# A change to a kernel

A Trainium2 kernel in raw Bass. Each change is traced through the code before it is run; then its result is given, and at the end why.

## The inputs

From the reference program:

~~~python
kernel_name = 'mk_decoder_preln_d1_seqx_r4_30eed7'
~~~

The reference program's inputs, by name, type and shape:

~~~text
x: float32 [8, 256, 256]
ctx_1024: float32 [8, 256, 256]
L0_attn_w1: float32 [256, 256]
L0_attn_w2: float32 [256, 256]
L0_attn_w3: float32 [256, 256]
L0_attn_conv_w: float32 [256, 1, 3]
L0_attn_conv_b: float32 [256]
L0_attn_A_w: float32 [512, 256]
L0_attn_A_b: float32 [512]
L0_attn_B_w: float32 [512, 256]
L0_attn_B_b: float32 [512]
L0_attn_C_w: float32 [256, 512]
L0_attn_C_b: float32 [256]
L0_attn_D_w: float32 [256, 256]
L0_attn_D_b: float32 [256]
L0_attn_dl_w: float32 [512, 256]
L0_attn_dl_b: float32 [512]
L0_xattn_WQ: float32 [256, 256]
L0_xattn_bQ: float32 [256]
L0_xattn_WK: float32 [256, 256]
L0_xattn_bK: float32 [256]
L0_xattn_WV: float32 [256, 256]
L0_xattn_bV: float32 [256]
L0_xattn_WO: float32 [256, 256]
L0_xattn_bO: float32 [256]
L0_ffn_router_w: float32 [8, 256]
L0_ffn_w1: float32 [8, 256, 1024]
L0_ffn_w2: float32 [8, 1024, 256]
~~~

## The kernel

This version passes the check below. Parts that the changes do not touch are left out, as marked.

~~~python
from contextlib import ExitStack
import concourse.bass as bass
from concourse import mybir
F32 = mybir.dt.float32
F32R = mybir.dt.float32r
BF16 = mybir.dt.bfloat16
F16 = mybir.dt.float16
U32 = mybir.dt.uint32
ALU = mybir.AluOpType
ACT = mybir.ActivationFunctionType
AX = mybir.AxisListType
P = 128
B, L, D = 8, 256, 256
N = B * L
DC = D // P
NT = N // P
BLK = 512
TPB = BLK // P
# ... lines 19 to 21 left out
HEADS, HD = 16, 16
SCALE = 1.0 / HD ** 0.5
E, K, FF = 8, 2, 1024
FC = FF // P
CAP = int(1.25 * N * K / E) + 1
ST = 6
SP_ = -(-CAP // (ST * 4)) * 4
# ... lines 29 to 33 left out
NEG = -1e30
VP = 2 * HD
MIX = {}
# ... lines 37 to 53 left out
    def sb(name, shape, dt=F32):
        return ctx.enter_context(nc.sbuf_tensor(f"{prefix}_{name}", shape, dt))
# ... lines 56 to 58 left out
def ge(eng, sem, value):
    if value > 0:
        eng.wait_ge(sem, value)
class Chain:
    def __init__(self, eng, sem):
        self.eng, self.sem, self.n = eng, sem, 0
    def step(self, ins):
        self.n += 1
        ins.then_inc(self.sem, 1)
    def settled(self):
        self.eng.wait_ge(self.sem, self.n)
def split_product(pe, out, parts, first=True, last=True):
    n = 0
    for (lh, ll), (rh, rl) in parts:
        for a, b in ((lh, rh), (lh, rl), (ll, rh)):
            mm = pe.matmul(out, a, b, start=first and n == 0, stop=last and n == 3 * len(parts) - 1)
            n += 1
    return mm
def variance_and_mean(dve, own, ve_sem, st, mom, ve, s):
# ... lines 78 to 80 left out
    own.settled()
    own.step(dve.tensor_scalar(mom[:, 0, s], mom[:, 1, s], 0.5, None, ALU.mult))
    own.step(dve.scalar_tensor_tensor(mom[:, 2, s], mom[:, 2, s], 0.25, mom[:, 2, s], ALU.mult, ALU.mult))
    own.step(dve.tensor_scalar(mom[:, 3, s], mom[:, 3, s], 1.0 / D, EPS, ALU.mult, ALU.add))
    own.settled()
    dve.tensor_tensor(ve[:, s], mom[:, 2, s], mom[:, 3, s], ALU.add).then_inc(ve_sem, 1)
def constants(nc, ctx):
# ... lines 88 to 94 stand in the diff
    pool.memset(c["mhalf"][:, :], -0.5).then_inc(S["zero"], 1)
    pool.memset(c["ident"][:, :], 0.0).then_inc(S["zero"], 1)
    pool.wait_ge(S["zero"], 2)
    pool.affine_select(out=c["ident"][:, :], in_=c["ident"][:, :], compare_op=ALU.not_equal, fill=1.0, base=0,
                       pattern=[[-1, P]], channel_multiplier=1).then_inc(S["ident"], 1)
# ... lines 100 to 117 stand in the diff
HIGH_ORDER = ("w1", "dl_w", "A_w", "B_w", "D_w", "WQ", "w2")
LOW_VECTOR = ("w1", "dl_w", "A_w", "B_w", "D_w")
LOW_GPSIMD = ("WQ", "w2")
PAIRS = ("Q", "T", "D", "W1", "W2", "TC", "W3", "K", "V", "C", "TQ")
def mixer_and_projections(nc, sems, c, x_sb, bo, a, disp, qd, kd, vd):
    with ExitStack() as ctx:
        sb, pb = memory(ctx, nc, "m")
        S = sems["m"]
# ... lines 126 to 150 left out
        vf = sb("vf", [P, TPB, HEADS * VP])
        banks = [pb(f"bank{n}", [P, BLK]) for n in range(8)]
        def weights(name, k, m0, m):
            at, _, out = MIX[name]
            s = slice(at + k * out + m0, at + k * out + m0 + m)
            return wh[:, s], wl[:, s]
        def columns(name):
            at, kc, out = MIX[name]
# ... lines 159 to 172 left out
        def pair(i, name, n):
            return banks[4 + 2 * ((len(PAIRS) * i + PAIRS.index(name)) % 2) + n]
# ... lines 175 to 181 stand in the diff
            @block.sync
            def _(sp):
                def weight(name, sem):
                    at, kc, out = MIX[name]
                    src = a["L0_xattn_" + name] if name in ("WQ", "WK", "WV") else a["L0_attn_" + name]
                    sp.dma_start(stage[:, at:at + kc * out].rearrange("p (k o) -> p k o", k=kc),
                                 src.rearrange("(k p) o -> p k o", p=P)).then_inc(S[sem], 16)
# ... lines 189 to 193 left out
                def load_context(i):
                    ge(sp, S["cT"], DC * i)
                    sp.dma_start(cin[:, :, :], rows(a["ctx_1024"], i)).then_inc(S["c_in"], 16)
                def store(i, dst, sem, done):
                    sp.wait_ge(S[done], DC * (i + 1))
                    for e in range(2):
                        for n, part in enumerate((qkh, qkh, qkl) if dst is qd else (qkh, qkl, qkh)):
                            sp.dma_start(dst.rearrange("(k e s q) n -> e s q k n", k=DC, e=2, s=3)[e, n][:, :, i * BLK:(i + 1) * BLK],
                                         part[64 * e:64 * e + 64, :, :].bitcast(F32)).then_inc(S[sem], 16)
                def store_v(i):
                    sp.wait_ge(S["vf"], 2 * (i + 1))
                    sp.dma_start(vd[i * BLK:(i + 1) * BLK, :].rearrange("(t p) v -> p t v", p=P), vf[:, :, :]).then_inc(S["v_st"], 16)
                load_x(0)
                weight("w1", "in_w1")
                for dst, src in ((cw, a["L0_attn_conv_w"].rearrange("(k p) t -> p k t", p=P)), (cb, a["L0_attn_conv_b"])):
                    sp.dma_start(dst[:], src).then_inc(S["in_conv"], 16)
# ... lines 210 to 212 left out
                for dst, src in ((dlb, a["L0_attn_dl_b"]), (Ab, a["L0_attn_A_b"]), (Bb, a["L0_attn_B_b"]),
                                 (Cb, a["L0_attn_C_b"]), (Db, a["L0_attn_D_b"])):
                    sp.dma_start(dst[:], src).then_inc(S["in_bias"], 16)
# ... lines 216 to 225 left out
                for dst, src in ((bq, a["L0_xattn_bQ"]), (bk, a["L0_xattn_bK"]), (bv[:, 0:D], a["L0_xattn_bV"].to_broadcast([P, D])),
                                 (bv[:, D:2 * D], a["L0_xattn_bV"].to_broadcast([P, D])),
                                 (bo, a["L0_xattn_bO"].to_broadcast([P, D]))):
                    sp.dma_start(dst[:, :], src).then_inc(S["in_rest"], 16)
                for i in range(NBLK + 2):
# ... lines 231 to 237 left out
                    if i == 1:
                        sp.wait_ge(S["blank"], 1)
# ... lines 240 to 242 left out
                sp.wait_ge(S["q_st"], 96 * NBLK)
                sp.wait_ge(S["k_st"], 96 * NBLK)
                sp.wait_ge(S["v_st"], 16 * NBLK)
                sp.wait_ge(S["blanked"], 16 * E)
            @block.gpsimd
            def _(pool):
# ... lines 249 to 260 left out
                def low(name, out, src, high, high_sem, n, count):
                    pool.wait_ge(S[high_sem], count)
                    pool.tensor_tensor(out[:, n, :], src, high[:, n, :].bitcast(F32), ALU.subtract).then_inc(S[name], 1)
# ... lines 264 to 276 left out
                for i in range(NBLK + 2):
# ... lines 278 to 284 left out
                    if i == 0:
                        low_weights(("w2", "w3"))
                        power(3, ve1, rstd1, slice(2 * TPB, NT))
                        split_done(pool, "D_w")
# ... lines 289 to 295 stand in the diff
                    if now:
                        g_low(i, 1)
# ... lines 298 to 307 left out
            def _(act):
                def high_weights(names, sem):
                    first, last = columns(names[0]).start, columns(names[-1]).stop
                    act.wait_ge(S[sem[0]], sem[1])
                    act.activation(wh[:, first:last], stage[:, first:last], ACT.Copy).then_inc(S["wh"], 1)
                def normed(i):
                    act.wait_ge(S["off1"], 1 if i == 1 else 2)
                    ge(act, S["xT"], DC * i)
                    ge(act, S["qT"], DC * (i - 2))
                    for t in range(TPB):
                        n = TPB * i + t
                        act.activation(xn[:, t, :], tile(n), ACT.Identity, bias=off1[:, n:n + 1], scale=rstd1[:, n:n + 1])\
                            .then_inc(S["xn"], 1)
                def x_high(i):
                    for k in range(DC):
                        act.wait_ge(S["xT"], DC * i + k + 1)
                        ge(act, S["v"], 2 * (i - 1))
                        act.activation(xbh[:, k, :], pair(i - 1, "T", k)[:, :], ACT.Copy).then_inc(S["xh"], 1)
                def before_conv(i, m):
# ... lines 327 to 329 left out
                    src = pair(i - 1, "W1", m)[:, :]
                    act.activation(ypad[:, m, :, 1:L + 1], src.rearrange("p (b l) -> p b l", b=2), ACT.Copy)
                    act.activation(cv[:, m, :], src, ACT.Identity, bias=cb[:, m:m + 1], scale=cw[:, m, 1:2]).then_inc(S["tap"], 1)
# ... lines 333 to 336 left out
                def s_high(i, m):
# ... lines 338 to 340 left out
                    act.activation(sh[:, m, :], cv[:, m, :], ACT.Copy).then_inc(S["sh"], 1)
# ... lines 342 to 482 left out
            def _(pe):
                def turn(out, src, sem, each=None):
                    for k in range(DC):
                        for t in range(TPB):
                            if each and k == 0:
                                pe.wait_ge(S[each[0]], each[1] + t + 1)
                            mm = pe.transpose(out[k][:, t * P:(t + 1) * P], src[:, t, k * P:(k + 1) * P], c["ident"][:, :])
# ... lines 490 to 543 left out
                def w3(i):
# ... lines 545 to 548 left out
                    for n in range(2):
                        for j in range(2):
# ... lines 551 to 562 left out
                            mm = pe.matmul(out, *parts[-1], start=False, stop=True, skip_group_check=True)
# ... lines 564 to 571 left out
                def values(i):
                    ge(pe, S["x_out"], 2 * i)
                    pe.wait_ge(S["dx"], DC * (i + 1))
                    for n in range(2):
                        for j in range(2):
                            tok = slice((2 * n + j) * P, (2 * n + j + 1) * P)
                            mm = split_product(pe, pair(i, "V", n)[:, j * D:(j + 1) * D],
# ... lines 579 to 627 left out
            def _(dve):
# ... lines 629 to 685 left out
                    dve.scalar_tensor_tensor(e[:, n % 2, :], ring("A", m)[:, :], Ab[:, m:m + 1], e[:, n % 2, :],
                                             ALU.add, ALU.mult).then_inc(S["ring"], 1)
# ... lines 688 to 708 left out
                def summed(i, m):
# ... lines 710 to 714 left out
                    for b in range(2):
                        s = slice(b * L, (b + 1) * L)
                        src = pair(i, "C", m)[:, s]
# ... lines 718 to 723 left out
                def normed(i):
                    dve.wait_ge(S["rstd"], i + 4)
                    dve.wait_ge(S["xT"], DC * upto(i + 3))
                    for t in range(TPB):
                        n = TPB * i + t
                        dve.tensor_scalar(xn[:, t, :], tile(n), mom2[:, 0, n:n + 1], rstd2[:, n:n + 1],
                                          ALU.subtract, ALU.mult).then_inc(S["xn2"], 1)
# ... lines 731 to 738 left out
                def value(i, n):
# ... lines 740 to 743 left out
                    for s in range(2):
                        ins = dve.tensor_tensor(v_rows(n, s), v_heads(pair(i, "V", n), s), v_heads(bv, s), ALU.add)
# ... lines 746 to 848 left out
def attention_route_experts(nc, sems, c, x_sb, bo, wo_w, router_w, qd, kd, vd, md, disp, w1, w2, out):
    W1 = DC * FF
    W2 = FC * D
    HU = 2 * FC
    TU = 2 * DC
    FG = E * FC
    TOK, E0, DW, WS = D, D + 1, D + 2, D + 3
    GR = 2 * B
    NS = 3 * GR
# ... lines 858 to 864 stand in the diff
        A, S, R, F = sems["a"], sems["w"], sems["r"], sems["f"]
        x3 = sb("x3", [P, NT, XW])
        rw, wo = sb("rw", [P, DC, E]), sb("wo", [P, DC, D])
        st, mom = sb("st", [P, TPB, 6]), sb("mom", [P, 4, TPB])
        ve, rstd, off = sb("ve", [P, TPB]), sb("rstd", [P, TPB]), sb("off", [P, TPB])
        xt = sb("xt", [P, DC, BLK])
        m8, i8 = sb("m8", [P, TPB, 8]), sb("i8", [P, TPB, 8], U32)
        ef, hot = sb("ef", [P, K, TPB]), sb("hot", [P, K, TPB, E])
        both = sb("both", [P, NT, E], BF16)
        tmp, rank = sb("tmp", [P, K, TPB, E]), sb("rank", [P, K, TPB])
# ... lines 875 to 877 left out
        one, wr = sb("one", [P, TPB]), sb("wr", [P, TPB])
# ... lines 879 to 882 left out
        with ExitStack() as early:
            sba, pba = memory(early, nc, "a")
# ... lines 885 to 895 stand in the diff
        rows = [sb(f"rows{n}", [SP_, ST, XW]) for n in range(2)]
        ws, wm, to = sb("ws", [SP_, 2, ST]), sb("wm", [SP_, ST]), sb("to", [SP_, 3, ST], U32)
        xh = [sb(f"xh{n}", [P, DC, SLOTS], F32R) for n in range(2)]
        xl = [sb(f"xl{n}", [P, DC, SLOTS], F32R) for n in range(2)]
        th, v = sb("th", [P, 2, HALF]), sb("v", [P, 4, HALF])
        hh, hl = sb("hh", [P, 3, SLOTS], F32R), sb("hl", [P, 3, SLOTS], F32R)
# ... lines 902 to 908 stand in the diff
            return m[:, :].rearrange("p (k f) -> p k f", k=DC)[:, :, f * P:(f + 1) * P]
        def w2_piece(m, f):
            return m[:, f * D:(f + 1) * D]
        def half(n):
            return slice(n * HALF, (n + 1) * HALF)
        def due(t, offset):
            i, r = divmod(t - offset, 12)
            return i if r == 0 and 0 <= i < NBLK else None
# ... lines 917 to 919 left out
        with nc.Block(no_gpsimd_drain=True) as block:
            @block.sync
            def _(sp):
                def lay(g):
                    b, k = divmod(g, 2)
                    ge(sp, A["st"], 3 * (g - ITEMS + 1))
                    for m, src in ((q3[g % ITEMS], qd), (k3[g % ITEMS], kd)):
                        rows = src.rearrange("(k e s r p) n -> k e (s r) p n", k=DC, e=2, s=3, r=HD)
                        for e in range(2):
# ... lines 929 to 936 stand in the diff
                        sp.dma_start(q3[g % ITEMS][at:at + 2, :, :].bitcast(F32),
                                     md.rearrange("(g n e p) t -> g e n p t", n=2, e=2, p=4)[g, e]).then_inc(A[f"m_in{g % 2}"], 16)
                def values(b):
                    ge(sp, A["pv"], 6 * (b - 1))
                    sp.dma_start(v32[b % 2][:, :, :], vd[b * L:(b + 1) * L, :].rearrange("(t p) v -> p t v", p=P))\
# ... lines 942 to 954 left out
                def store_base(i):
                    sp.wait_ge(S["base"], i + 1)
# ... lines 957 to 959 left out
                sp.wait_ge(A["minus"], 2 * ITEMS)
# ... lines 961 to 963 left out
                sp.dma_start(rw[:, :, :], router_w.rearrange("(k p) e -> p k e", p=P)).then_inc(S["rw"], 16)
                for h in range(2):
                    for j in range(4):
                        at = 2 * HD * j + HD * h
                        src = wo_w.rearrange("(k h j v) d -> h j v k d", k=DC, h=2, j=4)[h, j]
                        sp.dma_start(wo[at:at + HD, :, :], src).then_inc(S["rw"], 16)
# ... lines 970 to 992 left out
            def _(pool):
                def with_bias(i):
                    m = x_sb[:, i * TPB * D:(i + 1) * TPB * D].rearrange("p (t d) -> p t d", d=D)
                    pool.tensor_tensor(m, m, bo[:, :].unsqueeze(1).to_broadcast([P, TPB, D]), ALU.add).then_inc(S["xb"], 1)
# ... lines 997 to 999 left out
                def base(i):
                    pool.wait_ge(S["x3"], TPB * (i + 1))
                    m = x_sb[:, i * TPB * D:(i + 1) * TPB * D].rearrange("p (t d) -> p t d", d=D)
                    pool.tensor_tensor(m, m, x3[:, i * TPB:(i + 1) * TPB, 0:D], ALU.add).then_inc(S["base"], 1)
                def scatter(i, n):
                    t, k = divmod(n, K)
                    t += i * TPB
                    if n == 0:
                        pool.wait_ge(S["tok"], 1)
                        pool.wait_ge(R["si"], i + 1)
                        pool.wait_ge(R["wr"], 3 * (i + 1))
                    pool.indirect_dma_start(
                        out=disp, out_offset=bass.IndirectOffsetOnAxis(ap=si[:, k, t:t + 1], axis=0),
                        in_=x3[:, t, :], in_offset=None,
                        bounds_check=E * SLOTS - 1, oob_is_err=False).then_inc(R["sent"], 16)
                def low_w1(e, f):
                    pool.wait_ge(F["w1h"], FC * e + f + 1)
                    pool.tensor_tensor(w1_piece(w1l, f), w1_piece(s1[e % 2], f), w1_piece(w1h, f).bitcast(F32), ALU.subtract)\
                        .then_inc(F["w1l"], 1)
# ... lines 1019 to 1032 left out
                        out=out, out_offset=bass.IndirectOffsetOnAxis(ap=to[:, e % 3, t:t + 1], axis=0),
                        in_=y[e % 2][:, t, :], in_offset=None, bounds_check=N + SLOTS - 1, oob_is_err=True,
                        compute_op=ALU.add).then_inc(F["added"], 16)
                for m in k3:
# ... lines 1037 to 1046 stand in the diff
                    with_bias(i)
                for t in range(END):
                    if due(t, BOTH) is not None:
# ... lines 1050 to 1057 stand in the diff
                low(0)
                for e in range(E):
                    for f in range(FC):
                        g = FC * e + f
# ... lines 1062 to 1067 left out
                for t in range(ST):
                    give(E - 1, t)
                pool.wait_ge(F["added"], 16 * ST * E)
            @block.scalar
            def _(act):
                def exps(n):
# ... lines 1074 to 1086 stand in the diff
                    act.wait_ge(S["xT"], 2 * i + j + 1)
                    ge(act, S["lg"], i)
                    act.activation(xt[:, :, j * L:(j + 1) * L], bank0[:, :].rearrange("p (k t) -> p k t", k=DC), ACT.Copy)\
                        .then_inc(S["xt"], 1)
                def ratio(i):
                    act.wait_ge(R["d"], i + 1)
                    ge(act, R["wr"], 3 * i)
                    act.activation(ex[:, :], d[:, :], ACT.Exp).then_inc(R["ex"], 1)
                def high_w1(e, f):
                    act.wait_ge(F[f"s1_{e % 2}"], 16 * (e // 2 + 1))
                    ge(act, F["h"], HU * (e - 1) + 2 * f + 2)
                    act.activation(w1_piece(w1h, f), w1_piece(s1[e % 2], f), ACT.Copy).then_inc(F["w1h"], 1)
                def turned(e, n):
                    f, k = divmod(n, DC)
                    act.wait_ge(F["T"], TU * e + n + 1)
                    ge(act, F["h"], HU * (e - 1))
                    act.activation(xh[e % 2][:, k, half(f)], tb[n % 2][:, 0:HALF], ACT.Copy).then_inc(F["xh"], 1)
# ... lines 1104 to 1107 left out
                def high(n):
# ... lines 1109 to 1111 left out
                    act.activation(hh[:, g % 3, half(u)], v[:, n % 4, :], ACT.Copy).then_inc(F["hh"], 1)
                def result(e, t):
                    if t < 2:
                        act.wait_ge(F["y"], 2 * e + 1)
                    else:
                        act.wait_ge(F["r"], FC * (e + 1))
                    act.wait_ge(F["ws"], e + 1)
# ... lines 1119 to 1140 stand in the diff
                    silu(n)
                for n in (0, 1):
                    high(n)
                for e in range(E):
                    for f in range(FC):
                        g = FC * e + f
# ... lines 1147 to 1151 left out
                        if e + 1 < E:
                            high_w1(e + 1, f)
                            if f in (3, 4):
                                turned(e + 1, 2 * (f - 3))
                                turned(e + 1, 2 * (f - 3) + 1)
                    for t in (0, 1, 4, 5):
                        result(e, t)
            @block.tensor
# ... lines 1160 to 1175 stand in the diff
                        pe.wait_ge(A[f"laid{g % ITEMS}"], LAID * (g // ITEMS + 1))
                    q, kx = q3[g % ITEMS], k3[g % ITEMS]
                    todo = [(p, e) for p in (range(4) if s == 0 else (2 * s - 2, 2 * s - 1)) for e in range(2)]
                    for n, (p, e) in enumerate(todo):
                        rows, keys = slice(64 * e, 64 * e + 3 * HD), P if s == 0 else L
                        tok = slice(0, P) if s == 0 else slice(P, L)
                        at = e * 4 * P + (p if s == 0 else p % 2) * keys
                        mm = pe.matmul(sbank[:, at:at + keys], q[rows, p, tok], kx[rows, p, 0:keys], start=False,
# ... lines 1184 to 1198 stand in the diff
                        pe.wait_ge(A[f"m_in{g % 2}"], 32 * (g // 2 + 1))
                    q, kx = q3[g % ITEMS], k3[g % ITEMS]
                    for p, e in heads(g, s):
                        rows = slice(64 * e, 64 * e + 3 * HD + 2)
                        tok = slice(P, L) if s == 2 else slice(0, L)
                        key = slice(P, L) if s == 2 else slice(0, P)
                        w = P if s == 2 else L
                        at = e * 4 * P + (p if s == 2 else p % 2) * w
                        mm = pe.matmul(tbank[:, at:at + w], kx[rows, p, key], q[rows, p, tok], start=False, stop=True,
                                       skip_group_check=True)
                    mm.then_inc(A["st"], 1)
                def weigh(n):
                    g, s = divmod(n, 3)
                    b, k = divmod(g, 2)
                    pe.wait_ge(A["exp"], n + 1)
# ... lines 1214 to 1245 stand in the diff
                    pe.wait_ge(A["o"], 2 * b + 2)
                    if b % 2 == 0:
# ... lines 1248 to 1250 left out
                    for t in range(2):
                        for k in range(DC):
                            at = (b % 2) * L + t * P
                            mm = pe.matmul(bank0[:, t * D:(t + 1) * D], ot[:, k, at:at + P], wo[:, k, :],
                                           start=k == 0, stop=k == DC - 1)
                    mm.then_inc(S["y"], 1)
                def x3_turn(i, j):
# ... lines 1258 to 1262 left out
                    for k in range(DC):
                        for t in range(2):
                            mm = pe.transpose(bank0[:, k * L + t * P:k * L + (t + 1) * P],
                                              x3[:, TPB * i + 2 * j + t, k * P:(k + 1) * P], c["ident"][:, :])
# ... lines 1267 to 1273 stand in the diff
                        for k in range(DC):
                            mm = pe.matmul(lb[:, t * E:(t + 1) * E], xt[:, k, t * P:(t + 1) * P], rw[:, k, :],
                                           start=k == 0, stop=k == DC - 1)
# ... lines 1277 to 1283 stand in the diff
                        t0 = max(n + 1 - TPB * i, 0)
                        pe.matmul(own[:, t0:TPB, :], c["onesb"][:, :],
                                  both[:, n, :].unsqueeze(1).to_broadcast([P, TPB - t0, E]),
                                  start=n == 0, stop=False, skip_group_check=True)
                    pe.matmul(own, c["before"][:, :], both[:, TPB * i:TPB * (i + 1), :], start=False, stop=True,
                              skip_group_check=True).then_inc(R["rb"], 1)
                def turn(e, n):
# ... lines 1291 to 1294 left out
                    for t in range(3):
                        mm = pe.transpose(tb[n % 2][:, t * SP_:(t + 1) * SP_], rows[e % 2][:, 3 * f + t, k * P:(k + 1) * P],
                                          c["ident"][0:SP_, 0:SP_])
                    mm.then_inc(F["T"], 1)
# ... lines 1299 to 1311 left out
                def result(g):
# ... lines 1313 to 1316 left out
                    for t in range(ST):
# ... lines 1318 to 1323 left out
                        for a, b in ((hh, w2h), (hh, w2l), (hl, w2h)):
                            mm = pe.matmul(eb[t // 2][0:SP_, (t % 2) * D:(t % 2 + 1) * D], a[:, g % 3, s], w2_piece(b, f),
                                           start=f == 0 and t % 2 == 0 and n == 0, stop=f == FC - 1 and n == 2,
                                           skip_group_check=True)
                            n += 1
                        if f == FC - 1 and t in (1, 3):
                            mm.then_inc(F["y"], 1)
# ... lines 1331 to 1336 stand in the diff
                        if due(t, TURN + j) is not None:
                            x3_turn(due(t, TURN + j), j)
                    if due(t, LOGITS) is not None:
# ... lines 1340 to 1355 stand in the diff
                    turn(0, n)
                hidden(0)
                for e in range(E):
                    for f in range(FC):
                        g = FC * e + f
# ... lines 1361 to 1367 left out
            def _(dve):
                own = Chain(dve, R["step"])
                step, settled = own.step, own.settled
                def maxima(u):
# ... lines 1372 to 1394 stand in the diff
                    dve.wait_ge(S["y"], b + 1)
                    m = x_sb[:, 2 * b * D:(2 * b + 2) * D]
# ... lines 1397 to 1403 left out
                def offset(i):
                    dve.wait_ge(S["rstd"], i + 1)
                    dve.scalar_tensor_tensor(off[:, :], mom[:, 0, :], -1.0, rstd[:, :], ALU.mult, ALU.mult).then_inc(S["off"], 1)
                def choose(i):
# ... lines 1408 to 1412 left out
                    for t in range(TPB):
                        dve.max_index(i8[:, t, :], m8[:, t, :], lb[:, t * E:(t + 1) * E]).then_inc(R["i8"], 1)
                    ge(dve, R["ex"], i)
                    dve.tensor_tensor(d[:, :], m8[:, :, 1], m8[:, :, 0], ALU.subtract).then_inc(R["d"], 1)
                    dve.wait_ge(R["i8"], TPB * (i + 1))
# ... lines 1418 to 1423 left out
                    dve.tensor_tensor(both[:, mine, :], hot[:, 0, :, :], hot[:, 1, :, :], ALU.add).then_inc(R["both"], 1)
                    dve.tensor_copy(x3[:, mine, E0], ef[:, 0, :]).then_inc(R["wr"], 1)
                    dve.wait_ge(R["ex"], i + 1)
# ... lines 1427 to 1430 left out
                    dve.tensor_tensor(x3[:, mine, WS], ex[:, :], wr[:, :], ALU.mult).then_inc(R["wr"], 1)
                    dve.wait_ge(R["wr"], 3 * i + 2)
                    dve.tensor_tensor(x3[:, mine, DW], wr[:, :], x3[:, mine, WS], ALU.subtract).then_inc(R["wr"], 1)
                def place(i):
                    mine = slice(TPB * i, TPB * (i + 1))
                    dve.wait_ge(R["rb"], i + 1)
                    counts = rb.rearrange("p (t e) -> p t e", t=TPB)
                    dve.tensor_tensor(tmp[:, :, :, :], counts.unsqueeze(1).to_broadcast([P, K, TPB, E]), hot[:, :, :, :],
                                      ALU.mult).then_inc(R["tmp"], 1)
                    dve.wait_ge(R["tmp"], i + 1)
                    step(dve.tensor_reduce(rank[:, :, :], tmp[:, :, :, :], AX.X, ALU.add))
                    settled()
                    step(dve.tensor_scalar(far[:, :, :], rank[:, :, :], float(CAP), float(FAR), ALU.is_ge, ALU.mult))
                    step(dve.scalar_tensor_tensor(at_[:, :, :], ef[:, :, :], float(SLOTS), rank[:, :, :], ALU.mult, ALU.add))
                    settled()
                    dve.tensor_tensor(si[:, :, mine], at_[:, :, :], far[:, :, :], ALU.add).then_inc(R["si"], 1)
                def split_w2(e, f):
                    dve.wait_ge(F[f"s2_{e % 2}"], 16 * (e // 2 + 1))
                    ge(dve, F["r"], FC * (e - 1) + f + 1)
                    step(dve.tensor_copy(w2_piece(w2h, f), w2_piece(s2[e % 2], f)))
                    settled()
                    dve.tensor_tensor(w2_piece(w2l, f), w2_piece(s2[e % 2], f), w2_piece(w2h, f).bitcast(F32), ALU.subtract)\
                        .then_inc(F["w2l"], 1)
# ... lines 1454 to 1462 left out
                def turned(e, n):
                    f, k = divmod(n, DC)
                    dve.wait_ge(F["xh"], TU * e + n + 1)
                    dve.tensor_tensor(xl[e % 2][:, k, half(f)], tb[n % 2][:, 0:HALF], xh[e % 2][:, k, half(f)].bitcast(F32),
                                      ALU.subtract).then_inc(F["xl"], 1)
                def gate(n):
# ... lines 1469 to 1472 left out
                    dve.scalar_tensor_tensor(v[:, n % 4, :], th[:, n % 2, :], 1.0, hb[n % 3][:, 0:HALF],
                                             ALU.add, ALU.mult).then_inc(F["v"], 1)
# ... lines 1475 to 1479 left out
                def result(e, t):
                    dve.wait_ge(F["y"], 2 * e + 2)
                    ge(dve, F["added"], 16 * ST * (e - 1))
                    dve.tensor_scalar(y[e % 2][:, t, :], eb[1][0:SP_, (t % 2) * D:(t % 2 + 1) * D], ws[:, e % 2, t:t + 1], None, ALU.mult)\
                        .then_inc(F["y_dve"], 1)
                for t in range(-LEAD, END):
# ... lines 1486 to 1493 stand in the diff
                        x2(batch_due(t))
                    if due(t, NORM) is not None:
# ... lines 1496 to 1505 stand in the diff
                gate(0)
                gate(1)
                low(0)
                for e in range(E):
                    for f in range(FC):
                        g = FC * e + f
# ... lines 1512 to 1526 left out
def build(nc, a, out):
    with ExitStack() as ctx:
        sems = {phase: Sems(ctx, nc, phase) for phase in "mawrf"}
        sb, _ = memory(ctx, nc, "g")
# ... lines 1531 to 1534 left out
        md = nc.dram_tensor("md", (2 * B * K * 8, L), F32).ap()
# ... lines 1536 to 1539 left out
        attention_route_experts(nc, sems, c, x_sb, bo, a["L0_xattn_WO"], a["L0_ffn_router_w"], qd, kd, vd, md, disp,
# ... lines 1541 to 1577 left out
~~~

## The check

Each version is built for the chip and then run in the instruction-level simulator with its race detector on. The run must end, and the outputs must be finite and agree with the reference within bounds. A version can fail by a data race, a semaphore race, a deadlock, NaN or inf, wrong values, a read of memory that it has not written, or a refusal by the build. The simulator fills memory that was never written with NaN and refuses most reads of bytes that still belong to an earlier tile.

## Change 1, to the kernel above

~~~diff
--- before.py
+++ after.py
@@ -88,7 +88,7 @@
     sb, _ = memory(ctx, nc, "c")
     return {
         "ident": sb("ident", [P, P]), "identb": sb("identb", [P, P], BF16), "identr": sb("identr", [P, P], F32R),
-        "mask": sb("mask", [P, P], BF16), "before": sb("before", [P, P], BF16), "onesb": sb("onesb", [P, P], BF16),
+        "later": sb("later", [P, 2, 2, P], BF16), "laterT": sb("laterT", [P, 2, 2, P], BF16), "before": sb("before", [P, P], BF16), "onesb": sb("onesb", [P, P], BF16),
         "blank": sb("blank", [SP_, ST, XW]), "mhalf": sb("mhalf", [P, NT]), "iota": sb("iota", [P, E]),
     }
 def first_constants(pool, S, c):
@@ -100,18 +100,22 @@
 def other_constants(pool, S, c):
     pool.memset(c["blank"][:, :, :], 0.0).then_inc(S["zero"], 1)
     pool.memset(c["identb"][:, :], 0.0).then_inc(S["zero"], 1)
-    pool.memset(c["mask"][:, :], 0.0).then_inc(S["zero"], 1)
+    pool.memset(c["later"][:, :, :, :], 0.0).then_inc(S["zero"], 1)
+    pool.memset(c["laterT"][:, :, :, :], 0.0).then_inc(S["zero"], 1)
     pool.memset(c["onesb"][:, :], 1.0).then_inc(S["zero"], 1)
     pool.memset(c["before"][:, :], 1.0).then_inc(S["zero"], 1)
     for e in range(E):
         pool.memset(c["iota"][:, e:e + 1], float(e)).then_inc(S["zero"], 1)
-    pool.wait_ge(S["zero"], 7 + E)
+    pool.wait_ge(S["zero"], 8 + E)
     pool.iota(c["blank"][:, :, D:D + 1].bitcast(U32), [[1, ST], [1, 1]], base=N, channel_multiplier=ST)\
         .then_inc(S["blank"], 1)
     pool.affine_select(out=c["identb"][:, :], in_=c["identb"][:, :], compare_op=ALU.not_equal, fill=1.0, base=0,
                        pattern=[[-1, P]], channel_multiplier=1).then_inc(S["constant"], 1)
-    pool.affine_select(out=c["mask"][:, :], in_=c["mask"][:, :], compare_op=ALU.is_ge, fill=NEG,
-                       base=0, pattern=[[-1, P]], channel_multiplier=1).then_inc(S["constant"], 1)
+    for e in range(2):
+        pool.affine_select(out=c["later"][:, e, :, :], in_=c["later"][:, e, :, :], compare_op=ALU.is_ge, fill=NEG,
+                           base=P // 2 * e, pattern=[[-P // 2, 2], [1, P]], channel_multiplier=-1).then_inc(S["constant"], 1)
+        pool.affine_select(out=c["laterT"][:, e, :, :], in_=c["laterT"][:, e, :, :], compare_op=ALU.is_ge, fill=NEG,
+                           base=-P // 2 * e, pattern=[[P // 2, 2], [-1, P]], channel_multiplier=1).then_inc(S["constant"], 1)
     pool.affine_select(out=c["before"][:, :], in_=c["before"][:, :], compare_op=ALU.is_ge,
                        fill=0.0, base=-1, pattern=[[1, P]], channel_multiplier=-1).then_inc(S["constant"], 1)
 RING = {"dl": (0, 2, 5, 8), "A": (1, 3, 6, 9), "B": (4, 7, 10, 11)}
@@ -175,7 +179,7 @@
         def upto(i):
             return min(i, NBLK)
         def v_rows(n, s):
-            return vf[:, 2 * n:2 * n + 2, :].rearrange("p t (k j q v) -> p (t k) j q v", k=DC, j=4, q=4)[:, :, :, 3 * s, :]
+            return vf[:, 2 * n:2 * n + 2, :].rearrange("p t (k j q v) -> p (t k) j q v", k=DC, j=4, q=4)[:, :, :, 2 * s, :]
         def v_heads(m, s):
             return m[:, :].rearrange("p (k s j v) -> p k s j v", s=2, j=4, v=HD)[:, :, s, :, :]
         with nc.Block() as block:
@@ -289,7 +293,7 @@
                     if now:
                         g_low(i, 0)
                     if i == 0:
-                        pool.memset(vf[:, :, :], 0.0).then_inc(S["vzero"], 1)
+                        pool.memset(vf[:, :, :], 1.0).then_inc(S["vzero"], 1)
                     if last and now:
                         z_low(i - 1, 0)
                         z_low(i - 1, 1)
@@ -858,7 +862,7 @@
     LEAD = 7
     ITEMS = 4
     LAID = 16 * 4
-    PROJECT, BOTH, NORM, TURN, LOGITS, RANKS, SEND = 8, 14, 16, 17, 21, 24, 25
+    PROJECT, BOTH, NORM, TURN, LOGITS, RANKS, SEND = 8, 14, 16, 18, 22, 24, 26
     END = 12 * (NBLK - 1) + SEND + TPB * K
     with ExitStack() as ctx:
         sb, pb = memory(ctx, nc, "w")
@@ -885,11 +889,12 @@
             q3 = [sba(f"q3_{n}", [P, 4, L], F32R) for n in range(ITEMS)]
             k3 = [sba(f"k3_{n}", [P, 4, L], F32R) for n in range(ITEMS)]
             v32 = [sba(f"v32_{n}", [P, 2, HEADS * VP]) for n in range(2)]
-            ones = sba("ones", [P, 2, VP])
-            nm = [sba(f"nm{n}", [P, 2, 2, 4]) for n in range(2)]
-            mt = [sba(f"mt{n}", [8, 2, L], F32R) for n in range(2)]
+            nm = [sba(f"nm{n}", [P, 2, 4, 2]) for n in range(2)]
+            mx = sba("mx", [P, 2, 2 * 8], F32R)
+            mt = [sba(f"mt{n}", [P, 32]) for n in range(2)]
             pr = [sba(f"pr{n}", [P, 8 * P]) for n in range(3)]
-            rc, ot = sba("rc", [P, L]), sba("ot", [P, DC, BLK])
+            po, rc = sba("po", [P, 2, DC * 4, VP]), sba("rc", [P, 2, DC * 4])
+            on, ot = sba("on", [P, L]), sba("ot", [P, DC, BLK])
             sbank, tbank = pba("scores", [P, 8 * P]), pba("turned", [P, 8 * P])
             obank = [pba(f"out{n}", [P, 4 * P]) for n in range(2)]
             bank0, bank1 = pba("shared0", [P, 4 * P]), pba("shared1", [P, 4 * P])
@@ -902,7 +907,7 @@
         y = [sb(f"y{n}", [SP_, ST, D]) for n in range(2)]
         b0, b1, b2, b3, b4, b5, b6, b7 = [pb(f"bank{n}", [P, 512]) for n in range(8)]
         tb, hb, eb = (b0, b1), (b2, b3, b7), (b4, b5, b6)
-        mt_bank, lb, rb = bank1[0:8, 0:L], bank1[:, L:L + TPB * E], bank1[:, L + TPB * E:L + 2 * TPB * E]
+        lb, rb = bank1[:, L:L + TPB * E], bank1[:, L + TPB * E:L + 2 * TPB * E]
         def tile(m, n):
             return m[:, n * D:(n + 1) * D]
         def w1_piece(m, f):
@@ -929,8 +934,8 @@
                             sp.dma_start(m[64 * e:64 * e + 3 * HD, :, :].bitcast(F32), rows[k, e][:, :, b * L:(b + 1) * L])\
                                 .then_inc(A[f"laid{g % ITEMS}"], 16)
                 def maxima(g):
-                    sp.wait_ge(A["ml"], g + 1)
-                    sp.dma_start(md.rearrange("(g n h) t -> g h n t", n=2, h=8)[g], mt[g % 2][:, :, :].bitcast(F32)).then_inc(A["md"], 16)
+                    sp.wait_ge(A["mx"], g + 1)
+                    sp.dma_start(md.rearrange("(g c) (t j q) -> g j (c t) q", c=16, t=2, q=32)[g], mt[g % 2][:, :]).then_inc(A["md"], 16)
                     sp.wait_ge(A["md"], 16 * (g + 1))
                     for e in range(2):
                         at = 64 * e + 3 * HD
@@ -1037,10 +1042,6 @@
                     for e in range(2):
                         pool.memset(m[64 * e + 32:64 * e + 64, :, :].bitcast(F32), -1.0).then_inc(A["minus"], 1)
                 pool.wait_ge(A["minus"], 2 * ITEMS)
-                pool.memset(ones[:, :, :], 0.0).then_inc(A["ones"], 1)
-                pool.wait_ge(A["ones"], 1)
-                for n in range(2):
-                    pool.memset(ones[:, n, n * HD:(n + 1) * HD], 1.0).then_inc(A["ones"], 1)
                 pool.iota(x3[:, :, TOK:TOK + 1].bitcast(U32), [[P, NT], [1, 1]], base=0, channel_multiplier=1)\
                     .then_inc(S["tok"], 1)
                 for i in range(NBLK):
@@ -1050,8 +1051,8 @@
                         power(due(t, BOTH))
                     if due(t, TURN) is not None:
                         base(due(t, TURN))
-                    if t % 4 == 2 and t // 4 < FC:
-                        low_w1(0, t // 4)
+                    if t % 6 == 3 and t // 6 < FC:
+                        low_w1(0, t // 6)
                     for n in range(TPB * K):
                         if due(t, SEND + n) is not None:
                             scatter(due(t, SEND + n), n)
@@ -1074,13 +1075,9 @@
                     act.wait_ge(A["st"], n + 1)
                     ge(act, A["pv"], n - 2)
                     act.activation(pr[n % 3][:, :], tbank[:, :], ACT.Exp, scale=SCALE).then_inc(A["exp"], 1)
-                def maxima_high(g):
-                    act.wait_ge(A["mT"], g + 1)
-                    ge(act, A["md"], 16 * (g - 1))
-                    act.activation(mt[g % 2][:, 0, :], mt_bank, ACT.Copy).then_inc(A["mh"], 1)
-                def normed(i):
+                def normed(i, j):
                     act.wait_ge(S["off"], i + 1)
-                    for t in range(TPB):
+                    for t in (2 * j, 2 * j + 1):
                         act.activation(x3[:, TPB * i + t, 0:D], tile(x_sb, TPB * i + t), ACT.Identity,
                                        bias=off[:, t:t + 1], scale=rstd[:, t:t + 1]).then_inc(S["x3"], 1)
                 def x3_copy(i, j):
@@ -1119,22 +1116,19 @@
                     ge(act, F["added"], 16 * ST * (e - 1))
                     act.activation(y[e % 2][:, t, :], eb[t // 2][0:SP_, (t % 2) * D:(t % 2 + 1) * D], ACT.Copy,
                                    scale=ws[:, e % 2, t:t + 1]).then_inc(F["y_act"], 1)
-                maxima_high(0)
-                maxima_high(1)
                 for t in range(END):
                     if t < NS:
                         exps(t)
-                    if t % 3 == 2 and (t + 4) // 3 < GR:
-                        maxima_high((t + 4) // 3)
-                    if due(t, NORM) is not None:
-                        normed(due(t, NORM))
+                    for j in range(2):
+                        if due(t, NORM + 1 + j) is not None:
+                            normed(due(t, NORM + 1 + j), j)
                     for j in range(2):
                         if due(t, TURN + j) is not None:
                             x3_copy(due(t, TURN + j), j)
                     if due(t, LOGITS) is not None:
                         ratio(due(t, LOGITS))
-                    if t % 4 == 2 and t // 4 < FC:
-                        high_w1(0, t // 4)
+                    if t % 6 == 3 and t // 6 < FC:
+                        high_w1(0, t // 6)
                 for n in range(TU):
                     turned(0, n)
                 for n in (0, 1):
@@ -1160,16 +1154,20 @@
             def _(pe):
                 def heads(g, s):
                     return [(p, e) for p in range(4) for e in range(2) if s == 2 or p // 2 == s]
+                def corners(bank, start, m, later):
+                    for r in range(2):
+                        for e in range(2):
+                            tile_rows = slice(64 * e, 64 * e + 64)
+                            out = bank[:, e * 4 * P:(e + 1) * 4 * P].rearrange("q (p k) -> q p k", p=m)
+                            pe.matmul(out[:, :, start + 64 * r:start + 64 * r + 64], later[tile_rows, e, r, :],
+                                      c["identb"][tile_rows, tile_rows].unsqueeze(1).to_broadcast([64, m, 64]),
+                                      start=r == 0, stop=False, skip_group_check=True)
                 def mask(u):
-                    s = u % 3
                     ge(pe, A["nm"], u)
-                    for e in range(2):
-                        bank = sbank[:, e * 4 * P:(e + 1) * 4 * P]
-                        out = bank.rearrange("q (p k) -> q p k", p=4) if s == 0 else \
-                            bank.rearrange("q (p k) -> q p k", p=2)[:, :, P:2 * P]
-                        n = 4 if s == 0 else 2
-                        pe.matmul(out, c["identb"][:, :], c["mask"][:, :].unsqueeze(1).to_broadcast([P, n, P]),
-                                  start=True, stop=False, skip_group_check=True)
+                    if u % 3 == 0:
+                        corners(sbank, 0, 4, c["later"])
+                    else:
+                        corners(sbank, P, 2, c["later"])
                 def scores(u):
                     g, s = divmod(u, 3)
                     if s == 0:
@@ -1184,15 +1182,8 @@
                                        stop=True, skip_group_check=True)
                     mm.then_inc(A["s"], 1)
                 def turned_mask(n):
-                    s = n % 3
                     ge(pe, A["exp"], n)
-                    for e in range(2):
-                        bank = tbank[:, e * 4 * P:(e + 1) * 4 * P]
-                        out = bank.rearrange("k (p q) -> k p q", p=4) if s == 2 else \
-                            bank.rearrange("k (p q) -> k p q", p=2)[:, :, 0:P]
-                        m = 4 if s == 2 else 2
-                        pe.matmul(out, c["mask"][:, :], c["identb"][:, :].unsqueeze(1).to_broadcast([P, m, P]),
-                                  start=True, stop=False, skip_group_check=True)
+                    corners(tbank, 0, 4 if n % 3 == 2 else 2, c["laterT"])
                 def turned(n):
                     g, s = divmod(n, 3)
                     if s == 0:
@@ -1214,32 +1205,17 @@
                     if s == 0:
                         ge(pe, A["o"], g - 1)
                         pe.wait_ge(A[f"v_in{b % 2}"], 16 * (b // 2 + 1))
-                        if g == 0:
-                            pe.wait_ge(A["ones"], 3)
                     t, w = (1, P) if s == 2 else (0, L)
                     for h in ((0, 1) if s == 2 else (s,)):
-                        for part in range(2):
-                            for j in range(4):
-                                jj, e = divmod(j, 2)
-                                p = 2 * h + jj
-                                at = e * 4 * P + (p if s == 2 else p % 2) * w
-                                head = 8 * k + 2 * j + h
-                                lhs = ones[:, h, :] if part else v32[b % 2][:, t, head * VP:(head + 1) * VP]
-                                mm = pe.matmul(obank[g % 2][32 * j:32 * j + 32, part * L + L - w:part * L + L], lhs,
-                                               pr[n % 3][:, at:at + w], start=s == 0 and part == 0, stop=True,
-                                               skip_group_check=True)
+                        for j in range(4):
+                            jj, e = divmod(j, 2)
+                            p = 2 * h + jj
+                            at = e * 4 * P + (p if s == 2 else p % 2) * w
+                            head = 8 * k + 2 * j + h
+                            mm = pe.matmul(obank[g % 2][32 * j:32 * j + 32, (h + 1) * L - w:(h + 1) * L],
+                                           v32[b % 2][:, t, head * VP:(head + 1) * VP], pr[n % 3][:, at:at + w],
+                                           start=s == 0, stop=True, skip_group_check=True)
                     mm.then_inc(A["pv"], 1)
-                def turn_maxima(g):
-                    pe.wait_ge(A["nm"], 3 * g + 3)
-                    ge(pe, A["ml"], g)
-                    i = (3 * g - 4 - LOGITS) // 12
-                    ge(pe, R["i8"], TPB * (i + 1))
-                    i = (3 * g - 4 - RANKS) // 12
-                    ge(pe, R["tmp"], i + 1)
-                    for q in range(2):
-                        mm = pe.matmul(mt_bank[:, q * P:(q + 1) * P], nm[g % 2][:, q, :, :].rearrange("p e h -> p (e h)"),
-                                       c["ident"][:, :], start=True, stop=True)
-                    mm.then_inc(A["mT"], 1)
                 def project(b):
                     if b == 0:
                         pe.wait_ge(S["rw"], 16 * 9)
@@ -1267,7 +1243,6 @@
                     mm.then_inc(S["xT"], 1)
                 def logits(i):
                     pe.wait_ge(S["xt"], 2 * (i + 1))
-                    pe.wait_ge(A["ml"], min(4 * i + 9, GR))
                     ge(pe, R["i8"], TPB * i)
                     ge(pe, R["tmp"], i)
                     for t in range(TPB):
@@ -1277,7 +1252,6 @@
                     mm.then_inc(S["lg"], 1)
                 def ranks(i):
                     pe.wait_ge(R["both"], i + 1)
-                    pe.wait_ge(A["ml"], min(4 * i + 10, GR))
                     ge(pe, R["tmp"], i)
                     own = rb.rearrange("p (t e) -> p t e", t=TPB)
                     for n in range(TPB * (i + 1) - 1):
@@ -1331,6 +1305,14 @@
                     mm.then_inc(F["r"], 1)
                 for t in range(-LEAD, END):
                     u = t + LEAD
+                    if 0 <= t < NS:
+                        turned_mask(t)
+                    if u < NS:
+                        mask(u)
+                    if 0 <= t < NS:
+                        turned(t)
+                    if u < NS:
+                        scores(u)
                     if batch_due(t) is not None:
                         project(batch_due(t))
                     for j in range(2):
@@ -1340,16 +1322,6 @@
                         logits(due(t, LOGITS))
                     if due(t, RANKS) is not None:
                         ranks(due(t, RANKS))
-                    if 0 <= t < NS:
-                        turned_mask(t)
-                    if u < NS:
-                        mask(u)
-                    if 0 <= t < NS:
-                        turned(t)
-                    if u < NS:
-                        scores(u)
-                    if t % 3 == 2 and 0 <= (t + 4) // 3 < GR:
-                        turn_maxima((t + 4) // 3)
                     if 1 <= t <= NS:
                         weigh(t - 1)
                 for n in range(TU):
@@ -1372,23 +1344,32 @@
                     g, s = divmod(u, 3)
                     dve.wait_ge(A["s"], u + 1)
                     if s == 0:
-                        ge(dve, A["mT"], g - 1)
-                        src, dst = sbank[:, :].rearrange("q (h k) -> q h k", h=8), nm[g % 2][:, 0, :, :].rearrange("q e h -> q (e h)")
+                        src, dst = sbank[:, :].rearrange("q (e p k) -> q e p k", e=2, p=4), nm[g % 2][:, :, :, 0]
                     else:
-                        src = sbank[:, :].rearrange("q (e p k) -> q e p k", e=2, p=2)
-                        dst = nm[g % 2][:, 1, :, 2 * s - 2:2 * s]
+                        src, dst = sbank[:, :].rearrange("q (e p k) -> q e p k", e=2, p=2), nm[g % 2][:, :, 2 * s - 2:2 * s, 1]
                     dve.tensor_reduce(dst, src, AX.X, ALU.max).then_inc(A["nm"], 1)
-                def maxima_low(g):
-                    dve.wait_ge(A["mh"], g + 1)
-                    dve.tensor_tensor(mt[g % 2][:, 1, :], mt_bank, mt[g % 2][:, 0, :].bitcast(F32), ALU.subtract).then_inc(A["ml"], 1)
+                def turn_maxima(g):
+                    dve.wait_ge(A["nm"], 3 * g + 3)
+                    ge(dve, A["mx"], g)
+                    flat = nm[g % 2][:, :, :, :].rearrange("q e p t -> q (e p t)")
+                    step(dve.tensor_copy(mx[:, 0, :], flat))
+                    settled()
+                    step(dve.tensor_tensor(mx[:, 1, :], flat, mx[:, 0, :].bitcast(F32), ALU.subtract))
+                    settled()
+                    ge(dve, A["md"], 16 * (g - 1))
+                    dve.transpose(mt[g % 2][:, :], mx[:, :, :].rearrange("q n c -> q (n c)").bitcast(F32)).then_inc(A["mx"], 1)
                 def divide(g):
                     b, k = divmod(g, 2)
                     dve.wait_ge(A["pv"], 3 * g + 3)
-                    step(dve.reciprocal(rc[:, :], obank[g % 2][:, L:2 * L]))
+                    step(dve.transpose(po[:, :, :, :].rearrange("p h j r -> p (h j r)"), obank[g % 2][:, :]))
+                    settled()
+                    step(dve.reciprocal(rc[:, :, :], po[:, :, :, HD]))
+                    settled()
+                    step(dve.tensor_tensor(on[:, :].rearrange("p (j h v) -> p h j v", h=2, v=HD), po[:, :, :, 0:HD],
+                                           rc[:, :, :].unsqueeze(3).to_broadcast([P, 2, 2 * 4, HD]), ALU.mult))
                     settled()
                     ge(dve, S["y"], b - 1)
-                    dve.tensor_tensor(ot[:, k, (b % 2) * L:(b % 2 + 1) * L], obank[g % 2][:, 0:L], rc[:, :], ALU.mult)\
-                        .then_inc(A["o"], 1)
+                    dve.transpose(ot[:, k, (b % 2) * L:(b % 2 + 1) * L], on[:, :]).then_inc(A["o"], 1)
                 def x2(b):
                     i, j = divmod(b, 2)
                     dve.wait_ge(S["xb"], i + 1)
@@ -1486,8 +1467,8 @@
                     u = t + LEAD
                     if u < NS:
                         maxima(u)
-                    if t % 3 == 2 and 0 <= (t + 4) // 3 < GR:
-                        maxima_low((t + 4) // 3)
+                    if u < NS and u % 3 == 2:
+                        turn_maxima(u // 3)
                     if t % 3 == 0 and 1 <= t // 3 <= GR:
                         divide(t // 3 - 1)
                     if batch_due(t) is not None:
@@ -1496,10 +1477,10 @@
                         offset(due(t, NORM))
                     if due(t, LOGITS) is not None:
                         choose(due(t, LOGITS))
-                    if due(t, RANKS) is not None:
-                        place(due(t, RANKS))
-                    if t >= 0 and t % 4 == 1 and t // 4 < FC:
-                        split_w2(0, t // 4)
+                    if due(t, RANKS + 1) is not None:
+                        place(due(t, RANKS + 1))
+                    if t % 6 == 5 and 0 <= t // 6 < FC:
+                        split_w2(0, t // 6)
                 slot_weights(0)
                 for n in range(TU):
                     turned(0, n)
~~~

### Trace

1. Hunks in order.
 - Constants: `mask` becomes `later` and `laterT`, each `[P,2,2,P]` BF16. The `zero` wait becomes 8+E, and four `affine_select` replace one.
 - `v_rows` takes `2 * s`; the `vf` memset becomes 1.0.
 - TURN, LOGITS, SEND become 18, 22, 26.
 - Early tiles: `ones` goes; `mx`, `po`, `on` arrive; `nm`, `mt`, `rc` change shape; `mt_bank` goes.
 - SP `maxima(g)`: waits on `A["mx"]`, new DRAM view of `md`.
 - Pool: `ones` fills go; `low_w1` cadence 6.
 - ACT: `maxima_high` goes; `normed(i, j)` runs in halves; `high_w1` cadence 6.
 - PE: `corners` builds both masks; `weigh` drops the ones products; `turn_maxima` and the `ml` waits go; mask and scores move ahead of project, turn and logits.
 - DVE: `maxima` writes the new `nm`; `turn_maxima` and `divide` use `dve.transpose`; `place` moves to RANKS+1; `split_w2` cadence 6.

2. Constants. Before: two memsets in `first_constants` plus five plus E, which is 7+E. Now six, so 8+E, matching the wait. `S["constant"]` rises to 6 instead of 3. `later` and `laterT` are read only in the second block, after the first `nc.Block()`.

3. Are the mask values right? `later[p,e,r,k]` keeps 0 where 64e - 64r + k - p >= 0. In `corners`, contraction row 64e+c meets `identb` column c, so output row q, column 64r+c holds the term q - (64r+c) >= 0: keys after the query get NEG. `laterT` at p = 64e+c gives 64r + c - k >= 0, so q >= k is kept. Both are causal.

4. `start=r == 0` in `corners`. Bank e (columns 512e to 512e+511) is one 2 KiB bank. The r=0 product clears its bits; r=1 finds its columns clear and overwrites. The scores with `start=False` then add on the corner and overwrite elsewhere. For s=1 the view is p=2, k=256, start P, so columns 128 to 255; turned with s<2 uses 0 to 127 of each 256. These equal the old areas.
 Do row tiles collide? The Trainium skill's PSUM page warns that different row tiles must not write one bank together. e=0 uses rows 0–63 into bank 0, e=1 rows 64–127 into bank 1, and scores use rows 64e to 64e+47 into bank e. Each bank sees one row tile, so this closes.

5. Values. `vf` has 512 columns as k2 j4 q4 v16; head 8k+2j+h owns q = 2h, 2h+1. `2 * s` fills the first half of both heads, and the second half stays 1.0. `weigh` thus yields, per quadrant j, 16 value rows and 16 sum rows.
 Item g: s=0 writes columns 0:256 with start, once per quadrant; s=1 writes 256:512 onto cleared bits; s=2 adds to 128:256 and 384:512. All 128 rows and 512 columns are written before `divide` reads them.

6. `divide`. The 32×32 block transpose gives `po[32j+x, h, J, r]`, token 32J+x, r below 16 values, r=16 the sum. `rc` is [P,2,8]. `on` column 32J+16h+v receives the quotient; its transpose puts it in `ot` row 32j+16h+v, column 32J+x. `wo` is loaded at `2 * HD * j + HD * h`, the same row.
 The product has three free dims (out strides 16, 32, 1); the skill's DVE page on operands names three 3-D patterns for tensor_tensor, so it fits. It has one PSUM-free pair of inputs, and the only PSUM operand is the first transpose's input.

7. Can `on` be overwritten while the last transpose of `divide(g)` reads it? That transpose increments `A["o"]`, which DVE does not itself wait on. `divide(g+1)` issues its own transpose and reciprocal with `settled()` after each before writing `on`. The DVE queue is strict FIFO with a pipeline flush between operations, and these later DVE operations have completed by then. This is a write after read. It closes. `po` is read by settled steps. `ot` is held by `ge(dve, S["y"], b - 1)`, and `obank` by `ge(pe, A["o"], g - 1)`.

8. Maxima. `nm` flat column is 8e+2p+t. s=0 fills t=0 for eight heads; s=1, 2 fill p 0–1 and 2–3 at t=1. `mx` column is 16n + flat; after the transpose, `mt[32j+16n+8e+2p+t, x]` is token 128t+32j+x.
 The DMA view "(g c) (t j q) -> g j (c t) q" has j=4, merged index 2c+t (strides 256 and 128 merge), so c = 8n+4e+p. The readback "(g n e p) t" uses exactly that row. 16 items of 16 rows make 256 rows, all of `md`.

9. Does the DMA accept `[4,32,32]` against `[128,32]`? Both name 4096 elements in the same order, with 32-element contiguous runs. Printed lines give no shape rule of the builder, and the Trainium skill does not say; nothing here shows a refusal.

10. Reuse of `mt`, `mx`, `nm`. g=2 waits `md` 16, transfer 0 done, before writing `mt[0]`; g=15 waits 224, transfers 0 to 13. `ge(dve, A["mx"], g)` frees `mx`. The two `nm` reads are settled before `maxima` at g+2 writes. The lines that call SP's `maxima` are left out. DVE waits at t = 3g-5 for an item published six steps before, and PE's `turned(g)` at t = 3g needs it, so the printed edges form no cycle.

11. Moved schedule. At t=18 ACT runs `exps(18)`, second half `normed`, then `x3_copy(0,0)`. PE runs `turned(18)` before `x3_turn`, so `exps` never waits behind a turn that needs ACT. At t=22 logits, choose and ratio alternate through `lg`, `d`, `ex`; ranks at 24 precedes place at 25, then scatter at 26. Logits for i+1 wait `R["tmp"]` i+1, so `place` has read `rb`; ranks wait `both`, after the `lb` reads. Dropping `mt_bank` leaves bank1 to these two, and PE's `ml` waits guarded only it.

12. Cadence 6: f = 0 to 7 at t=3..45 and t=5..47, all below END = 70. Negative t=-1 gives t//6 = -1 and is excluded.

13. Space. Early tiles go from 5504 bytes (ones 256, nm 128, mt 4096, rc 1024) to 3648 (nm 128, mx 128, mt 256, po 2048, rc 64, on 1024). Constants grow by 1792, so the attention phase falls by 64 bytes. The other phases grow by 1792, with totals left out.

14. Late tiles share early addresses. Their first writes follow the scatters, which follow project, `divide` and every `md` transfer through the semaphores.

15. Forecast: no certain fault is found. The riskiest new access is the `mt` store into the permuted `md` view, closed by the row match with "(g n e p) t -> g e n p t" and by `sp.wait_ge(A["mx"], g + 1)`. What remains is a builder refusal on shapes or space, or an unseen SP order. A pass is expected.

Verdict before the run: it passes the check (chance of passing: 75 in 100).

### Result

The version passed the check. It also gave the right result on a Trainium2 chip.

## Why change 1 passed

A near version failed with a data race:

~~~text
RaceCondition: Serialization hazard (Pool instruction with Q7 core 0 writing SBUF partitions 32-47 then Pool instruction with Q7 core 2 writing SBUF partitions 32-47): the earlier instruction is Pool instruction #87 and engine Pool is only synchronized with Pool instructions through #80 when the current instruction issues; two Q7 cores both reading, or both writing, the same 16 SBUF partitions at the same time can corrupt data and hang the Pool engine (seen on trn2 hardware). Make the Pool engine wait for the earlier instruction's completion before it issues the current one.
Earlier instruction:
[cut]
~~~

From that version to this one:

~~~diff
--- before.py
+++ after.py
@@ -863,5 +863,5 @@
     ITEMS = 4
     LAID = 16 * 4
-    PROJECT, BOTH, NORM, TURN, LOGITS, RANKS, SEND = 8, 14, 16, 19, 22, 24, 26
+    PROJECT, BOTH, NORM, TURN, LOGITS, RANKS, SEND = 8, 14, 16, 18, 22, 24, 26
     END = 12 * (NBLK - 1) + SEND + TPB * K
     with ExitStack() as ctx:
@@ -1042,4 +1042,5 @@
                     for e in range(2):
                         pool.memset(m[64 * e + 32:64 * e + 64, :, :].bitcast(F32), -1.0).then_inc(A["minus"], 1)
+                pool.wait_ge(A["minus"], 2 * ITEMS)
                 pool.iota(x3[:, :, TOK:TOK + 1].bitcast(U32), [[P, NT], [1, 1]], base=0, channel_multiplier=1)\
                     .then_inc(S["tok"], 1)
@@ -1305,4 +1306,12 @@
                 for t in range(-LEAD, END):
                     u = t + LEAD
+                    if 0 <= t < NS:
+                        turned_mask(t)
+                    if u < NS:
+                        mask(u)
+                    if 0 <= t < NS:
+                        turned(t)
+                    if u < NS:
+                        scores(u)
                     if batch_due(t) is not None:
                         project(batch_due(t))
@@ -1314,12 +1323,4 @@
                     if due(t, RANKS) is not None:
                         ranks(due(t, RANKS))
-                    if 0 <= t < NS:
-                        turned_mask(t)
-                    if u < NS:
-                        mask(u)
-                    if 0 <= t < NS:
-                        turned(t)
-                    if u < NS:
-                        scores(u)
                     if 1 <= t <= NS:
                         weigh(t - 1)
~~~

The easiest place to break was the Pool queue where the `ones` block was removed. The fills `pool.memset(m[64 * e + 32:64 * e + 64, :, :].bitcast(F32), -1.0)` over `k3` start at partition 32 or 96. Counted from the operand's start, Q7 core 0 serves partitions 32-47 in the e=0 fills. The next instruction, `pool.iota(x3[:, :, TOK:TOK + 1].bitcast(U32), ...)`, starts at partition 0, so core 2 serves 32-47.

The two write different tensors, yet the message's rule is about the same 16 SBUF partitions, not the same bytes. The Trainium skill's GPSIMD page supplies the reason: the next Pool instruction is not held back by the previous one's completion.

`pool.wait_ge(A["minus"], 2 * ITEMS)` settles all eight fills (four `k3` tiles, two halves each) before the `iota`. It stood in the passing kernel too, ahead of the `ones` memset. The near version lacked it: the message reports core 0 then core 2 writing partitions 32-47, with Pool synchronized only through #80 and the earlier instruction #87. That pair is likely an e=0 fill of `k3`, probably the last one, and the `iota`; the lines that name the two instructions are cut. The other differing hunks alter the block schedule and PE issue order, and do not touch this pair.

The trace in hindsight. The forecast was right, but no step examined the decisive Pool neighbours; step 1 only notes "`ones` fills go". Steps 3 to 8 did close the mask, value and maxima layouts, and their counts hold on recount.

Step 11 is false in "`exps` never waits behind a turn that needs ACT": PE issues `x3_turn(0, 0)` at t=18 before `turned(19)`, so `exps(19)` waits behind it. It reads `x3` tiles that ACT's `normed` issues at t=17, an earlier trip, so this adds no cycle.

The pass settles for the build step 9's DMA shape doubt and step 13's unformed totals. The calls to `maxima` in step 10 and the late-tile ordering in step 14 rested on left-out lines.

To carry over. When a Pool block is removed, check that a completion wait still separates Pool writes whose operands start at different partitions and so give the same 16 partitions to different Q7 cores, even when the tensors differ.
